# A change to a kernel

A Trainium2 kernel in raw Bass. Each change is traced through the code before it is run; then its result is given, and at the end why.

## The inputs

From the reference program:

~~~python
kernel_name = 'mk_vit_tower_d2_tok_img256_r4_cf2a62'
~~~

The reference program's inputs, by name, type and shape:

~~~text
x: float32 [4, 64, 64, 64]
L0_tok_qkv_w: float32 [192, 64]
L0_tok_qkv_b: float32 [192]
L0_tok_proj_w: float32 [64, 64]
L0_tok_proj_b: float32 [64]
L0_attn_W_qkv: float32 [192, 64]
L0_attn_W_proj: float32 [64, 64]
L0_attn_b_proj: float32 [64]
L0_attn_temperature: float32 [1]
L0_ffn_route_id: int32 [64]
L0_ffn_Wi: float32 [128, 64]
L0_ffn_bi: float32 [128]
L0_ffn_Wr: float32 [2, 16, 128, 128]
L0_ffn_br: float32 [2, 16, 128]
L0_ffn_Ws: float32 [2, 1, 128, 128]
L0_ffn_bs: float32 [2, 1, 128]
L0_ffn_Wo: float32 [64, 128]
L0_ffn_bo: float32 [64]
L1_attn_Wqkv: float32 [64, 192]
L1_attn_bqkv: float32 [192]
L1_ffn_weight: float32 [1, 8, 64, 64]
L1_ffn_proj_w: float32 [8, 64]
L1_ffn_proj_b: float32 [8]
L1_ffn_scale: float32 [1, 1, 64]
~~~

## The kernel

This version passes the check below. Parts that the changes do not touch are left out, as marked.

~~~python
from contextlib import ExitStack
import numpy as np
import concourse.bass as bass
from concourse import mybir
F32 = mybir.dt.float32
BF16 = mybir.dt.bfloat16
I32 = mybir.dt.int32
ALU = mybir.AluOpType
ACT = mybir.ActivationFunctionType
AX = mybir.AxisListType
P = 128
B, H, W, C = 4, 64, 64, 64
NH, HD = 8, 8
TOK = B * H * W
TILES = TOK // P
WIN = 8
QP = 4
NQ = QP * QP
HALF = 3
KS = QP + 2 * HALF
NKL = KS * KS
NKT = WIN * WIN
NC = W // QP
GUARD = 16
# ... lines 25 to 30 left out
TINY = 2.0 ** -126
# ... lines 32 to 46 left out
def shape_tables():
# ... lines 48 to 54 left out
    wpos = np.arange(WIN * W)
    pos = np.where((d < half)[:, None], (wpos // WIN % WIN)[None, :], (wpos % WIN)[None, :])
    ang = (pos.astype(np.float32) * f[:, None]).astype(np.float32)
    cos, sin = np.cos(ang), np.sin(ang) * np.where(d % 2 == 0, -1.0, 1.0)[:, None]
    scale = np.where(use < 2, np.float32(HD ** -0.5), np.float32(1.0))[:, None]
    t["cos"] = (cos * scale).astype(np.float32)
    t["sin"] = (sin * scale).astype(np.float32)
    own = (np.arange(P)[:, None] == np.arange(P)[None, :] + 2 * HD) & (use < 2)[None, :]
    t["key_shift"] = own.astype(np.float32)
    t["head_row"] = (use[:, None] == np.arange(2)[None, :]).astype(np.float32)
    t["top_rows"] = ((np.arange(P) % 32)[:, None, None] == 2 * np.arange(4)[None, :, None] + (np.arange(P) // C)[None, None, :]).astype(np.float32)
    row = np.arange(P)
    t["q_mask"] = ((row % C // HD)[:, None] == np.arange(NH)[None, :]).astype(np.float32)
    t["ones_h"] = np.broadcast_to(np.arange(4)[:, None] == np.arange(32)[None, :] // HD, (P, 4, 32)).astype(np.float32)
    t["head_mask"] = ((row % 32 // HD)[:, None] == np.arange(4)[None, :]).astype(np.float32)
    keys = np.zeros((2, C, 8, KS, KS), np.float32)
# ... lines 71 to 77 left out
    t["key_rows"] = keys.reshape(P, 8, NKL)[:, :, order].reshape(P, 8 * NKL)
    edge = np.zeros((STRIPS, 2, 8, KS, KS), np.float32)
# ... lines 80 to 83 left out
    t["edge"] = np.tile(edge.reshape(STRIPS, 2, 8, NKL)[:, :, :, order].reshape(STRIPS, 2, 8 * NKL), (B, 1, 1))
    far = np.abs(np.arange(KS)[:, None] - HALF - np.arange(QP)[None, :]) > HALF
    mask = np.zeros((2, C, NH, QP, QP), np.float32)
# ... lines 87 to 90 left out
    mask = mask.reshape(P, P)
    t["m_init"], t["q_rows"] = np.ascontiguousarray(mask.T), -mask
    i = np.arange(P, dtype=np.float64)
    t["decay"] = np.where(i[None, :] >= i[:, None], ALPHA ** -(i[:, None] + 1), 0.0).astype(np.float32)
    t["decay_q"] = np.tile((ALPHA ** (i + 1) / np.sqrt(C))[None, :], (P, 2)).astype(np.float32)
    keep = (np.arange(TOK // 256) % STRIPS != STRIPS - 1).astype(np.float32)
    t["keep"] = np.repeat(np.stack([keep, keep * np.float32(ALPHA ** P)])[None], P, 0)
    half, part, lane = np.arange(P) // 64, np.arange(P) % 64 // 16, np.arange(P) % 16 // NG
    t["part_mask"] = ((part[:, None, None] == np.arange(3)[None, :, None]) & (lane[:, None, None] == np.arange(2)[None, None, :])).astype(np.float32).reshape(P, 6)
    spread = np.zeros((P, 4, P), np.float32)
    group, line = np.arange(P) % 4, gate_line() // NG
    for n in range(4):
        spread[C + 32 * half + 2 * (4 * group + n) + line, n, np.arange(P)] = 1
    t["spread"] = spread.reshape(P, 4 * P)
    t["half_sum"] = (np.arange(P)[:, None] % C == np.arange(C)[None, :]).astype(np.float32)
    t["lane_sum"] = (np.arange(P)[:, None] % 32 == np.arange(32)[None, :]).astype(np.float32)
    t["decay_k"] = (ALPHA ** (P - 1 - i))[:, None].astype(np.float32)
    return t
def build(nc, a, out):
    ctx = ExitStack()
    with ctx:
        def sb(name, shape, dt=F32):
            return ctx.enter_context(nc.sbuf_tensor(name, shape, dt))
        def sem(name):
            return ctx.enter_context(nc.semaphore(name))
        bank = {n: ctx.enter_context(nc.psum_tensor("ps_" + n, [P, 512], F32)) for n in ("T", "J1", "AV", "OT")}
# ... lines 117 to 129 left out
        w_kq2, w_v2, w_p2, bias2 = sb("w_kq2", [P, P]), sb("w_v2", [P, C]), sb("w_p2", [P, C]), sb("bias2", [P, C])
        temp, head_mask = sb("temp", [P, 1]), sb("head_mask", [P, 4])
        w_i, b_i = sb("w_i", [P, HID]), sb("b_i", [P, 1])
        experts = sb("experts", [P, NLAY, NEXP + 1, HID + 1])
        shared = sb("shared", [P, NLAY, HID + 1])
        w_o, b_o = sb("w_o", [P, C]), sb("b_o", [P, C])
        w_qT, w_kT, w_qk3, w_v3 = sb("w_qT", [P, P]), sb("w_kT", [P, P]), sb("w_qk3", [P, P]), sb("w_v3", [P, C])
        w_gate, b_gate = sb("w_gate", [P, P]), sb("b_gate", [P, 1])
        w_parts, part_mask = sb("w_parts", [P, 16, 2, 2, 32], BF16), sb("part_mask", [P, 6])
        spread_f, spread = sb("spread_f", [P, 4 * P]), sb("spread", [P, 4 * P], BF16)
        lane_sum_f, lane_sum = sb("lane_sum_f", [P, 32]), sb("lane_sum", [P, 2, 32], BF16)
        half_sum_f, half_sum, scale_bc = sb("half_sum_f", [P, C]), sb("half_sum", [P, C], BF16), sb("scale_bc", [P, C])
        route_i, route_f, route_ok, route_x = sb("route_i", [1, 64], I32), sb("route_f", [1, 64]), sb("route_ok", [1, 64]), sb("route_x", [1, 64], I32)
        minus_half = sb("minus_half", [P, 4])
        zeros = sb("zeros", [C, 4 * C])
        xT = sb("xT", [P, 2, 512])
        t_cos, t_sin, rot = sb("t_cos", [P, 512]), sb("t_sin", [P, 512]), sb("rot", [P, 2, 512])
        prob1, rec1, aT1 = sb("prob1", [P, 4, 512]), sb("rec1", [P, 256]), sb("aT1", [P, 512])
        top1, top1_T = sb("top1", [P, 4, 32]), sb("top1_T", [P, P], BF16)
        tile_a, tile_b = sb("tile_a", [P, 2, 1024]), sb("tile_b", [P, 2, 1024])
        q_block, v_patch = tile_a, tile_b[0:NKL, :, :].rearrange("k a (p c) -> k a p c", c=C)
        key_st, key_patch, key_rows = sb("key_st", [P, 2, KS * W + 8]), sb("key_patch", [P, 2, 8 * NKL]), sb("key_rows", [P, 2, 8 * NKL])
# ... lines 152 to 157 left out
        kpad, q_sb, v_sb = sb("kpad", [C, 2, QP * W]), sb("q_sb", [P, 2, 256]), sb("v_sb", [P, 2, 2, C])
# ... lines 159 to 164 left out
        hidT = sb("hidT", [P, 3, 256])
        w_exp = sb("w_exp", [P, NLAY, HID + 1])
        ud3, kd3, v3, sd3 = sb("ud3", [P, 256]), sb("kd3", [P, 2, P]), sb("v3", [P, 2, C]), sb("sd3", [P, 2, P])
        state = sb("state", [P, 4, C])
        xs = sb("xs", [P, 256], BF16)
# ... lines 170 to 177 stand in the diff
        q_d = nc.dram_tensor("q_d", (NSTRIP, P, P), F32, kind="Internal").ap()
        o_v = out.rearrange("b (t p) c -> p (b t) c", p=P)
        s_w = sem("weights_loaded")
        s_later = sem("later_weights_loaded")
        s_shared = sem("shared_expert_made")
        s_qk = sem("query_key_product")
# ... lines 184 to 187 left out
        s_placed = sem("gate_weights_placed")
        s_gate_w = sem("gate_weights_in")
        s_clear = sem("gate_rows_cleared")
# ... lines 191 to 193 left out
        def times(count, most=None):
            if isinstance(count, int):
                return max(min(count, most) if most else count, 0) + 1
            return count + 1
# ... lines 198 to 204 left out
        L = named("pre", "stats", "mv", "veps", "rstd", "minus_mean", "shift", "xn", "xT_ps", "xT_sb", "kq_ps", "v_ps", "k_sb", "q_sb", "v_sb", "stored0", "stored1",
                  "padded", "biased")
        FF = named("ffn", "stats", "mv", "veps", "rstd", "xn", "xT_ps", "xT_sb", "w_in", "hid_ps", "hid_sb", "biased", "out_ps", "h_done")
        RT = named("ret", "stats", "mv", "veps", "rstd", "xn", "xT_ps", "xT_sb", "uv_ps", "ud", "v", "kd", "s_ps", "sd", "state", "out_ps", "h_done")
        BN = named("bin", "stats", "mv", "veps", "rstd", "xn", "xs", "g_ps", "gates", "x_ps", "xg", "x_in0", "x_in1", "w_ps", "sign", "clip",
# ... lines 210 to 214 left out
        k_tok = [tile_a[:, par, :].rearrange("k (w n) -> k w n", w=WIN) for par in range(2)]
        v_tok = [tile_b[:, par, :].rearrange("k (p s h e) -> k p s h e", p=4, s=2, h=4) for par in range(2)]
# ... lines 217 to 256 left out
        def pairs(eng, part, end=1):
            part(0, 0)
            part(0, 1)
            with eng.Fori(1, NT // 2 - end) as j:
                part(j, 0)
                part(j, 1)
            for j in range(NT // 2 - end, NT // 2):
                part(j, 0)
                part(j, 1)
# ... lines 266 to 269 left out
        NT = TOK // 512
        NS = TOK // 256
        def value_rows(i, group):
            first, n = ((0, QP), (1, 3), (NC - 1, 3))[group]
            src = v_d[bass.ds(i * (QP * W) + GUARD + first, NC), :]
            return bass.AP(src.tensor, src.offset, [[W * C, KS], [NC * C, n], [1, NC * C]])
# ... lines 276 to 280 left out
        def _(sp):
# ... lines 282 to 284 left out
            later = [(q_mask[:, :], a["q_mask"]), (ones_h[:, :, :], a["ones_h"]), (q_rows[:, :], a["q_rows"]), (m_sb[:, :], a["m_init"]),
                     (decay[:, :], a["decay"]), (decay_q[:, :], a["decay_q"]), (key_rows[:, 0, :], a["key_rows"]),
                     (key_rows[:, 1, :], a["key_rows"]), (decay_k[:, :], a["decay_k"]), (w_kq2[:, :], a["w_kq2"]), (w_v2[:, :], a["w_v2"]),
                     (w_p2[:, :], a["w_p2"]), (head_mask[:, :], a["head_mask"]), (bias2[:, :], a["b_p2"].broadcast_to((P, C))), (temp[:, :], a["temp"].broadcast_to((P, 1))),
                     (w_i[:, :], a["w_i"]), (b_i[:, :], a["b_i"]), (shared[:, :, :], a["shared"]), (w_o[:, :], a["w_o"]),
                     (b_o[:, :], a["b_o"].broadcast_to((P, C))), (w_qT[:, :], a["w_qT"]), (w_kT[:, :], a["w_kT"]), (w_v3[:, :], a["w_v3"]),
                     (w_gate[:, :], a["w_gate"]), (b_gate[:, :], a["b_gate"]), (part_mask[:, :], a["part_mask"]), (spread_f[:, :], a["spread"]),
                     (lane_sum_f[:, :], a["lane_sum"]), (half_sum_f[:, :], a["half_sum"]), (scale_bc[:, :], a["scale"].broadcast_to((P, C))), (route_i[:, :], a["route"]), (keep[:, :, :], a["keep"]),
# ... lines 293 to 299 left out
            x_in(0, 0)
            for dst, src in loads:
                sp.dma_start(dst, src).then_inc(s_w, 16)
            for n, (dst, src) in enumerate(later):
# ... lines 304 to 309 stand in the diff
            sp.wait_ge(s_const, NCONST)
            for at in (0, FLAT - EDGES):
                sp.dma_start(k_d[:, at:at + EDGES], zeros[:, 0:EDGES]).then_inc(L["padded"], 16)
                sp.dma_start(v_d[at:at + EDGES, :].rearrange("n c -> (n c)").rearrange("(p n) -> p n", p=C), zeros[:, 0:EDGES]).then_inc(L["padded"], 16)
            def store_rows(m, par):
# ... lines 315 to 318 left out
                sp.wait_ge(L["q_sb"], times(m + 1))
                settle(sp)
                sp.dma_start(q_d[bass.ds(m, 1), :, :].rearrange("t (x c) n -> c (t x) n", c=C),
                             q_sb[C:P, par, :].rearrange("c (a n) -> c a n", n=P)).then_inc(L["stored%d" % par], 16)
# ... lines 323 to 328 left out
            def keys_in(i, par):
# ... lines 330 to 334 left out
                for x in range(2):
                    sp.dma_start(key_st[rows_of(x), par, :], k_d[:, bass.ds(i * (QP * W) + GUARD - 8 + 8 * x, KS * W + 8)]).then_inc(T2["k_in%d" % par], 16)
            def edge_in(i, par):
                sp.wait_ge(T2["scores"], credited((i - 1) * 2))
                settle(sp)
                sp.dma_start(key_rows[EDGE[0]:C + EDGE[1] + 1, par, :], a["edge"][bass.ds(i, 1), :, :].rearrange("a x n -> (a x) n")).then_inc(T2["edge_in%d" % par], 16)
# ... lines 341 to 348 left out
            def strip(j, par):
                i = j * 2 + par
                flat = isinstance(i, int)
# ... lines 352 to 361 left out
            def weights_in(i):
                sp.wait_ge(FF["hid_sb"], times(i * 3))
                settle(sp)
                e = sp.value_load(route_x[0:1, bass.ds(i, 1)], min_val=0, max_val=NEXP)
                sp.dma_start(w_exp[:, :, :], experts[:, :, bass.ds(e, 1), :].rearrange("p l a n -> p l (a n)")).then_inc(FF["w_in"], 16)
# ... lines 367 to 370 left out
            def spread_in(g, par):
                sp.wait_ge(BN["xg"], times(g + 1))
                sp.wait_ge(BN["w_ps"], times((g - 1) * 8))
                for half in range(2):
                    for part in range(3):
                        at = C * half + 16 * part
                        sp.dma_start(x_parts[par][at:at + 16, :], xg[rows_of(half), :]).then_inc(BN["x_in%d" % par], 16)
            def strips(j, par):
                if not isinstance(j, int) or j < NS:
                    weights_in(j)
                p, g = inside(j - 7), inside(j - 4)
# ... lines 382 to 391 stand in the diff
        def _(gp):
            fills = [(tile_b[:, :, :], 0.0), (top1[:, :, :], 0.0), (ones_32[:, :, :], 0.0),
                     (ones_32[0:C, 0, 0:HD], 1.0), (ones_32[0:C, 1, HD:2 * HD], 1.0), (ones_32[C:P, 0, 2 * HD:3 * HD], 1.0),
                     (ones_32[C:P, 1, 3 * HD:4 * HD], 1.0), (experts[:, :, NEXP:NEXP + 1, :], 0.0), (xnp[:, :, :], 0.0), (xn_fg[:, :, :], 0.0),
                     (xn_r[:, :, :], 0.0), (xn_r[:, :, C:C + 1], 1.0), (kd3[:, :, :], 0.0), (minus_half[:, :], -0.5), (zeros[:, :], 0.0),
                     (kpad[:, :, :], 0.0), (state[:, :, :], 0.0), (w_parts[:, :, :, :, :], 0.0)]
# ... lines 398 to 401 left out
            for n, (dst, value) in enumerate(fills):
                if n:
                    gp.wait_ge(s_const, n)
                gp.memset(dst, value).then_inc(s_const, 1)
            gp.wait_ge(s_const, NCONST)
            def tok_turned(i, par):
                gp.wait_ge(T1["sin_in"], times(i + 1))
                settle(gp)
                gp.tensor_tensor(t_sin[:, :], t_sin[:, :], sin[:, :], ALU.mult).then_inc(T1["sin_mul"], 1)
                gp.wait_ge(T1["sin_mul"], times(i + 1))
                gp.wait_ge(T1["cos_mul"], times(i + 1))
                gp.wait_ge(T1["scores"], times(i - 1))
                settle(gp)
                gp.tensor_tensor(rot[:, par, :], t_cos[:, :], t_sin[:, :], ALU.add).then_inc(T1["rope"], 1)
            for i in range(6):
                tok_turned(i, i % 2)
            gp.wait_ge(s_later, 16 * NLATER)
            gp.tensor_tensor(shared[:, :, 0:HID], shared[:, :, 0:HID],
                             ident[:, :].rearrange("p (a n) -> p a n", a=1).broadcast_to((P, NLAY, P)), ALU.add).then_inc(s_shared, 1)
            gp.wait_ge(s_shared, 1)
            for l in range(NLAY):
                tok_turned(6 + l, l % 2)
                if l:
# ... lines 425 to 431 stand in the diff
            def patches(buf, part):
                v = buf
                near = bass.AP(v.tensor, v.offset + 8 + 4 * part, [list(v.ap[0]), [1, 4], [NC, QP * KS]])
                far = bass.AP(v.tensor, v.offset + 9 + 4 * part, [list(v.ap[0]), [1, 4], [NC - 2, 2], [W, KS], [NC, 3]])
                return near, far
            def inv_std(name, q, i):
                _, _, veps, rstd = ln_sb[name]
                gp.wait_ge(q["veps"], times(i + 1))
                gp.tensor_tensor(rstd[:, :], veps[:, :], minus_half[:, 0:veps.shape[1]], ALU.pow).then_inc(q["rstd"], 1)
            def pre_std(m):
                gp.wait_ge(L["xn"], times(m * 2))
                inv_std("pre", L, m)
                _, _, _, rstd = ln_sb["pre"]
                gp.wait_ge(L["rstd"], times(m + 1))
                gp.wait_ge(L["minus_mean"], times(m + 1))
                settle(gp)
                gp.tensor_tensor(shift[:, :], minus_mean[:, :], rstd[:, :], ALU.mult).then_inc(L["shift"], 1)
# ... lines 449 to 451 left out
            def bias_rows(m):
                gp.wait_ge(L["xn"], times((m + 1) * 2))
                settle(gp)
                gp.tensor_tensor(h[:, bass.ds(m * 2, 2), :], h[:, bass.ds(m * 2, 2), :],
                                 bias2[:, :].rearrange("p (a c) -> p a c", a=1).broadcast_to((P, 2, C)), ALU.add).then_inc(L["biased"], 1)
            def strip_patches(i, pair, par, part):
                own = slice(4 * part, 4 * (part + 1))
                gp.wait_ge(T2["q_in%d" % par], times((pair + 1) * 16))
                gp.wait_ge(T2["scores"], credited((i - 1) * 2 - 1 + part))
                settle(gp)
                gp.tensor_tensor(q_block[:, par, :].rearrange("c (p h q) -> c p h q", h=NH, q=NQ)[:, own, :, :],
                                 q_st[:, par, :].rearrange("c (p a q) -> c p a q", a=1, q=NQ)[:, own, :, :].broadcast_to((P, 4, NH, NQ)),
                                 q_mask[:, :].rearrange("c (a h e) -> c a h e", a=1, e=1).broadcast_to((P, 4, NH, NQ)),
                                 ALU.mult).then_inc(T2["q_block"], 1)
                gp.wait_ge(T2["k_in%d" % par], times((pair + 1) * 32))
                settle(gp)
                keys = key_patch[:, par, :].rearrange("c (p n) -> c p n", p=8)[:, own, :]
                near, far = patches(key_st[:, par, :], part)
                gp.tensor_copy(keys[:, :, 0:QP * KS], near).then_inc(T2["k_patch"], 1)
                gp.tensor_copy(keys[:, :, QP * KS:NKL].rearrange("c p (b r w) -> c p b r w", b=2, r=KS), far).then_inc(T2["k_patch"], 1)
            def front():
                for m in range(LEAD + 1):
                    norm_and_bias(m)
                gp.wait_ge(T1["scores"], times(NT))
# ... lines 476 to 478 left out
            def strip(j, par):
                i = j * 2 + par
                m = made(j, par)
                nxt = not isinstance(i, int) or i + 2 < NS
                if nxt:
                    strip_patches(i + 2, j + 1, par, 0)
                if not isinstance(m, int) or m < NS:
                    pre_std(m)
                if nxt:
                    strip_patches(i + 2, j + 1, par, 1)
                if not isinstance(m, int) or m < NS:
# ... lines 490 to 500 stand in the diff
                    inv_std("bin", BN, b)
                if e is not None:
                    inv_std("ffn", FF, e)
                    gp.wait_ge(FF["xn"], times((e + 1) * 2))
                    settle(gp)
                    gp.tensor_tensor(h[:, bass.ds(e * 2, 2), :], h[:, bass.ds(e * 2, 2), :],
# ... lines 507 to 512 stand in the diff
            pe.sem_inc(T2["scores"], CREDIT)
            pe.sem_inc(T2["av_done"], CREDIT)
            for stage in (FF, RT, BN):
                for signal in stage.values():
# ... lines 517 to 521 left out
            for _ in range(3):
                pe.matmul(s_tok[0][:, :], tile_b[:, 0, 0:P], tile_b[:, 0, 0:512], start=True, stop=True)
            pe.wait_ge(s_w, 16 * NFIRST)
            pe.wait_ge(s_const, NFIRST_CONST)
            pe.matmul(bank["AV"][:, 0:C], b_v1[:, :], w_p1[:, :], start=True, stop=True).then_inc(s_bias, 1)
# ... lines 527 to 535 left out
            def tok_keys(i, par):
                pe.wait_ge(T1["rope"], times(i + 1))
                settle(pe)
                for half, name in enumerate(("T", "J1")):
                    at = slice(256 * half, 256 * (half + 1))
                    pe.matmul(bank[name][:, at], key_shift[:, :], rot[:, par, at], start=True, stop=True).then_inc(T1["k_ps"], 1)
# ... lines 542 to 598 left out
            def tok_project(i):
                pe.wait_ge(T1["attn_out"], times(i + 1))
                pe.wait_ge(T1["v_sb"], times((min(i + 3, NT) if isinstance(i, int) else i + 3) * 4))
# ... lines 602 to 658 left out
            def pre_keys(m, par, added):
                pe.wait_ge(L["k_sb"], times(m))
                pe.wait_ge(L["q_sb"], times(m))
# ... lines 662 to 727 left out
            def project(i, taken):
                pe.wait_ge(L["k_sb"], times(taken))
                pe.wait_ge(L["q_sb"], times(taken))
# ... lines 731 to 774 left out
            pe.matmul(bank["AV"][:, C:C + P], w_qT[:, :], w_kT[:, :], start=True, stop=True).then_inc(s_qk, 1)
            def strips(j, par):
# ... lines 777 to 804 left out
                if q is not None:
                    if isinstance(q, int) and q == 0:
                        pe.wait_ge(BN["xg"], times(2))
# ... lines 808 to 812 left out
                if f is not None or g is not None:
                    if f is not None:
                        pe.wait_ge(FF["xn"], times((f + 1) * 2))
# ... lines 816 to 820 left out
                    pe.wait_ge(FF["xT_sb"], times(j - 1))
# ... lines 822 to 824 left out
                    mm.then_inc(FF["xT_ps"], 1)
# ... lines 826 to 833 left out
                if f is not None or g is not None:
                    pe.wait_ge(FF["xT_sb"], times(turns))
                    if f is not None:
                        pe.wait_ge(FF["h_done"], times(f))
# ... lines 838 to 840 left out
                    if f is not None:
                        pe.matmul(bank["J1"][:, 0:256], w_i[0:C, :], xfgT[0:C, :], start=True, stop=True).then_inc(FF["hid_ps"], 1)
                    if g is not None:
                        pe.matmul(bank["T"][:, 0:256], w_gate[C:P, :], xfgT[C:P, :], start=True, stop=True).then_inc(BN["g_ps"], 1)
                if r is not None:
                    pe.wait_ge(RT["xn"], times((r + 1) * 2))
                    pe.wait_ge(RT["h_done"], times(r))
# ... lines 848 to 850 left out
                    mm.then_inc(RT["xT_ps"], 1)
                if f is not None:
                    pe.wait_ge(FF["w_in"], times((f + 1) * 16))
                    pe.wait_ge(FF["hid_sb"], times(f * 3 + 1))
                    settle(pe)
                    pe.matmul(bank["J1"][:, 0:256], w_exp[:, 0, 0:HID], hidT[:, 0, :], start=True, stop=True).then_inc(FF["hid_ps"], 1)
                if q is not None:
                    signed(q, 2)
# ... lines 859 to 865 stand in the diff
                    for t in range(2):
                        mm = pe.matmul(bank["OT"][:, 256 + t * C:256 + (t + 1) * C], xrT[:, t * P:(t + 1) * P], w_v3[:, :], start=True, stop=True)
                    mm.then_inc(RT["uv_ps"], 1)
                if p is not None:
                    pe.wait_ge(BN["ysum"], times(p + 1))
                    pe.wait_ge(BN["ys"], times(p))
                    pe.wait_ge(FF["xT_sb"], times(turns))
# ... lines 873 to 875 left out
                    for t in range(2):
                        for x in range(2):
                            mm = pe.matmul(bank["T"][:, 256 + t * C:256 + (t + 1) * C], ysum[:, 256 * x + t * P:256 * x + (t + 1) * P], half_sum[:, :],
# ... lines 879 to 884 left out
                if f is not None:
                    pe.wait_ge(FF["hid_sb"], times(f * 3 + 2))
                    settle(pe)
                    pe.matmul(bank["J1"][:, 0:256], w_exp[:, 1, 0:HID], hidT[:, 1, :], start=True, stop=True).then_inc(FF["hid_ps"], 1)
                if g is not None:
                    if q is not None:
# ... lines 891 to 897 stand in the diff
                    mm.then_inc(BN["x_ps"], 1)
                if r is not None:
                    pe.wait_ge(RT["ud"], times(r + 1))
                    pe.wait_ge(RT["v"], times(r + 1))
                    pe.wait_ge(RT["kd"], times((r + 1) * 2))
# ... lines 903 to 907 left out
                    mm.then_inc(RT["s_ps"], 1)
# ... lines 909 to 912 left out
                if f is not None:
                    pe.wait_ge(FF["hid_sb"], times(f * 3 + 3))
                    settle(pe)
                    for t in range(2):
                        mm = pe.matmul(bank["J1"][:, t * C:(t + 1) * C], hidT[:, 2, t * P:(t + 1) * P], w_o[:, :], start=True, stop=True)
                    mm.then_inc(FF["out_ps"], 1)
                if g is not None:
                    pe.wait_ge(BN["xg"], times(g + 1))
                if q is not None:
                    weights(7, par, unit(7, par))
                if r is not None:
                    pe.wait_ge(RT["sd"], times(r + 1))
                    pe.wait_ge(RT["state"], times((r + 1) * 2))
                    settle(pe)
                    for t in range(2):
                        pe.matmul(bank["OT"][:, 256 + t * C:256 + (t + 1) * C], sd3[:, t, :], v3[:, t, :], start=True, stop=False)
                        mm = pe.matmul(bank["OT"][:, 256 + t * C:256 + (t + 1) * C], ud3[:, t * P:(t + 1) * P], state[:, 2 * par + t, :], start=False, stop=True)
# ... lines 930 to 936 stand in the diff
                    signed(q, 6)
                if n is not None:
                    weights(0, 1 - par, ring(8, par))
            staggered(pe, strips)
        @block.scalar
        def _(act):
# ... lines 943 to 958 left out
            def tok_keys(i, par):
                act.wait_ge(T1["scores"], times(i - 1))
                for half, name in enumerate(("T", "J1")):
# ... lines 962 to 966 left out
            def tok(j, par):
                i = j * 2 + par
                last = isinstance(i, int)
                act.wait_ge(T1["top_ps"], times(i + 1))
                act.activation(top1_T[:, :], s_tok[3][:, 0:P], ACT.Copy, scale=-1.0).then_inc(T1["top_sb"], 1)
                more = not last or i + 1 < NT
# ... lines 973 to 989 left out
            def pre_norm(m):
                _, mv, _, rstd = ln_sb["pre"]
# ... lines 992 to 994 left out
                for t in range(2):
                    act.activation(xn[:, t, :], h[:, bass.ds(m * 2 + t, 1), :].rearrange("p a c -> p (a c)"), ACT.Identity,
                                   bias=shift[:, t:t + 1], scale=rstd[:, t:t + 1]).then_inc(L["xn"], 1)
# ... lines 998 to 1013 left out
            def front():
                act.wait_ge(T1["h_done"], times(NT))
# ... lines 1016 to 1022 left out
                act.wait_ge(T1["av_done"], times(NT))
# ... lines 1024 to 1063 left out
            def strips(j, par):
# ... lines 1065 to 1071 left out
                if p is not None:
                    act.wait_ge(BN["y_part"], times(p * 4 + 4))
                    act.wait_ge(BN["y_ps"], times(p))
                    act.activation(ysum[:, :], bank["AV"][:, :], ACT.Copy).then_inc(BN["ysum"], 1)
                if f is not None or g is not None:
                    act.wait_ge(FF["xT_ps"], times(j))
                    act.activation(xfgT[:, :], bank["T"][:, 0:256], ACT.Copy).then_inc(FF["xT_sb"], 1)
# ... lines 1079 to 1083 left out
                if f is not None:
                    act.wait_ge(FF["hid_ps"], times(f * 3 + 1))
                    act.activation(hidT[:, 0, :], bank["J1"][:, 0:256], ACT.Relu, bias=b_i[:, 0:1]).then_inc(FF["hid_sb"], 1)
                if r is not None:
                    act.wait_ge(RT["xT_ps"], times(r + 1))
                    act.activation(xrT[:, :], bank["OT"][:, 0:256], ACT.Copy).then_inc(RT["xT_sb"], 1)
                if q is not None:
                    sign(3)
                if f is not None:
                    act.wait_ge(FF["hid_ps"], times(f * 3 + 2))
                    act.activation(hidT[:, 1, :], bank["J1"][:, 0:256], ACT.Relu, bias=w_exp[:, 0, HID:HID + 1]).then_inc(FF["hid_sb"], 1)
                if q is not None:
                    sign(4)
                if r is not None:
                    act.wait_ge(RT["ud"], times(r + 1))
                    act.activation(v3[:, :, :], bank["OT"][:, 256:384].rearrange("p (t c) -> p t c", t=2), ACT.Copy).then_inc(RT["v"], 1)
                if q is not None:
                    sign(5)
                if f is not None:
                    act.wait_ge(FF["hid_ps"], times(f * 3 + 3))
                    act.activation(hidT[:, 2, :], bank["J1"][:, 0:256], ACT.Relu, bias=w_exp[:, 1, HID:HID + 1]).then_inc(FF["hid_sb"], 1)
# ... lines 1105 to 1109 left out
        def _(dve):
            def moments(name, q, i, src):
                stats, mv, veps, _ = ln_sb[name]
                n = stats.shape[1]
                for t in range(n):
                    dve.bn_stats(stats[:, t, :], src(t)).then_inc(q["stats"], 1)
# ... lines 1116 to 1120 left out
                dve.tensor_scalar(veps[:, :], mv[:, :, 1], EPS, None, ALU.add).then_inc(q["veps"], 1)
            def normalize(name, q, i, src, dst, turned, count):
                _, mv, _, rstd = ln_sb[name]
                dve.wait_ge(q["rstd"], times(i + 1))
                dve.wait_ge(turned, times(count))
                for t in range(mv.shape[1]):
# ... lines 1127 to 1130 left out
                    dve.tensor_scalar(d, s, mv[:, t, 0:1], rstd[:, t:t + 1], ALU.subtract, ALU.mult).then_inc(q["xn"], 1)
# ... lines 1132 to 1138 left out
            dve.tensor_copy(bias1[:, :], bank["AV"][:, 0:C]).then_inc(s_bias, 1)
            dve.wait_ge(s_bias, 2)
            def routes():
# ... lines 1142 to 1146 left out
                dve.scalar_tensor_tensor(out=route_ok[:, :], in0=route_i[:, :], scalar=float(NEXP), in1=route_ok[:, :], op0=ALU.is_lt, op1=ALU.mult).then_inc(s_route, 1)
                dve.wait_ge(s_route, 2)
                dve.scalar_tensor_tensor(out=route_f[:, :], in0=route_i[:, :], scalar=-float(NEXP), in1=route_ok[:, :], op0=ALU.add, op1=ALU.mult).then_inc(s_parts, 1)
                dve.wait_ge(s_parts, 2)
                dve.tensor_scalar(route_x[:, :], route_f[:, :], float(NEXP), None, ALU.add).then_inc(s_route, 1)
            def tok_rope(i, par):
                dve.wait_ge(T1["qk_ps"], times(i + 1))
                dve.wait_ge(T1["rope"], times(i))
                dve.scalar_tensor_tensor(out=t_cos[:, :], in0=bank["T"][:, :], scalar=b_qk[:, 0:1], in1=cos[:, :], op0=ALU.add, op1=ALU.mult).then_inc(T1["cos_mul"], 1)
            def tok_rows(i):
                dve.wait_ge(T1["proj"], times(i + 1))
                settle(dve)
                dve.tensor_tensor(rows(i * 4, 4), bank["OT"][:, 0:256].rearrange("p (t c) -> p t c", t=4),
                                  bias1[:, :].rearrange("p (a c) -> p a c", a=1).broadcast_to((P, 4, C)), ALU.add).then_inc(T1["h_done"], 1)
            def tok_normalize(i):
                dve.wait_ge(T1["av_done"], times(i + 1))
                dve.reciprocal(rec1[:, :], bank["AV"][:, 256:512]).then_inc(T1["rec_done"], 1)
                dve.wait_ge(T1["rec_done"], times(i + 1))
                dve.wait_ge(T1["proj"], times(i))
                dve.tensor_tensor(aT1[:, 0:256].rearrange("r (y p x) -> r p y x", y=WIN, p=4),
                                  bank["AV"][:, 0:256].rearrange("r (p y x) -> r p y x", p=4, y=WIN),
                                  rec1[:, :].rearrange("r (p y x) -> r p y x", p=4, y=WIN), ALU.mult).then_inc(T1["attn_out"], 1)
# ... lines 1169 to 1192 left out
            def pre_moments(m):
                dve.wait_ge(L["shift"], times(m))
                moments("pre", L, m, row(m * 2))
                dve.tensor_scalar(minus_mean[:, :], ln_sb["pre"][1][:, :, 0], -1.0, None, ALU.mult).then_inc(L["minus_mean"], 1)
            def pre_queries(m, pair, par):
                dve.wait_ge(L["kq_ps"], times(m + 1))
                dve.wait_ge(L["stored%d" % par], times(pair * 48))
                dve.tensor_scalar(q_sb[C:P, par, :].rearrange("c (p r w) -> c p r w", p=16, r=QP),
                                  bank["J1"][C:P, 256:512].rearrange("c (r w p) -> c p r w", p=16, r=QP),
                                  temp[C:P, :], float(HD ** -0.5), ALU.mult, ALU.mult).then_inc(L["q_sb"], 1)
# ... lines 1203 to 1208 left out
            def weigh(i):
# ... lines 1210 to 1214 left out
                for hd in range(4):
                    src, own = bank["AV"][:, hd * P:(hd + 1) * P], head_mask[:, hd:hd + 1]
                    if hd == 0:
                        dve.tensor_scalar(aT1[:, 0:P], src, own, None, ALU.mult).then_inc(T2["picked"], 1)
                    else:
                        dve.wait_ge(T2["picked"], times(i * 4 + hd))
                        settle(dve)
                        dve.scalar_tensor_tensor(out=aT1[:, 0:P], in0=src, scalar=own, in1=aT1[:, 0:P], op0=ALU.mult, op1=ALU.add).then_inc(T2["picked"], 1)
# ... lines 1223 to 1225 left out
                dve.tensor_tensor(aT1[:, 0:P], aT1[:, 0:P], rec2[:, :], ALU.mult).then_inc(T2["attn_out"], 1)
            def residual(i):
                dve.wait_ge(L["biased"], times(i + 1))
                dve.wait_ge(T2["proj"], times(i + 1))
                dve.tensor_tensor(rows(i * 2, 2), bank["J1"][:, 0:128].rearrange("p (t c) -> p t c", t=2), rows(i * 2, 2), ALU.add).then_inc(T2["h_done"], 1)
# ... lines 1231 to 1239 left out
            def strip(j, par):
# ... lines 1241 to 1243 left out
                more = not isinstance(nxt, int) or nxt < NS
                first, last = isinstance(i, int) and i == 0, isinstance(i, int) and i == NS - 1
# ... lines 1246 to 1254 left out
                    pre_queries(m, j + 2 + par, 1 - par)
                weigh(i)
            strips_ahead(dve, front, strip)
            residual(NS - 1)
# ... lines 1259 to 1291 stand in the diff
                if q is not None:
                    dve.wait_ge(BN["w_ps"], times(q * 8 + 2))
                    dve.wait_ge(BN["y_part"], times(q * 4 - 1))
                    dve.tensor_scalar(sgn[:, 1, :], unit(1, par)[:, :], -TINY, TINY, ALU.max, ALU.min).then_inc(BN["clip"], 1)
                if r is not None:
                    normalize("ret", RT, r, row(r * 2), lambda t: xn_r[:, t, 0:C], RT["xT_ps"], r)
                    dve.wait_ge(RT["s_ps"], times(r))
                    dve.wait_ge(RT["xn"], times((r + 1) * 2))
                    dve.tensor_scalar(kd3[:, 0, 0:C + 1], xn_r[:, 0, 0:C + 1], decay_k[:, :], None, ALU.mult).then_inc(RT["kd"], 1)
                    dve.tensor_scalar(kd3[:, 1, 0:C + 1], xn_r[:, 1, 0:C + 1], decay_k[:, :], keep[:, 0, bass.ds(r, 1)], ALU.mult, ALU.mult).then_inc(RT["kd"], 1)
                if b is not None:
                    dve.wait_ge(RT["out_ps"], times(b + 1))
                    dve.tensor_tensor(rows(b * 2, 2), bank["OT"][:, 256:384].rearrange("p (t c) -> p t c", t=2), rows(b * 2, 2), ALU.add).then_inc(RT["h_done"], 1)
                if g is not None:
                    dve.wait_ge(BN["g_ps"], times(g + 1))
                    dve.wait_ge(BN["xg"], times(g))
                    dve.tensor_scalar(gates[:, :], bank["T"][:, 0:256], b_gate[:, 0:1], 0.0, ALU.add, ALU.is_gt).then_inc(BN["gates"], 1)
                if b is not None:
                    dve.wait_ge(RT["h_done"], times(b + 1))
                    settle(dve)
                    moments("bin", BN, b, row(b * 2))
                if e is not None:
                    moments("ffn", FF, e, row(e * 2))
                if r is not None:
                    dve.wait_ge(RT["uv_ps"], times(r + 1))
                    dve.tensor_tensor(ud3[:, :], bank["OT"][:, 0:256], decay_q[:, :], ALU.mult).then_inc(RT["ud"], 1)
                if p is not None:
                    dve.wait_ge(BN["y_ps"], times(p + 1))
                    dve.wait_ge(BN["y"], times(p))
                    dve.tensor_tensor(ys[:, :, :], bank["T"][:, 256:256 + 2 * C].rearrange("p (t c) -> p t c", t=2),
                                      scale_bc[:, :].rearrange("p (a c) -> p a c", a=1).broadcast_to((P, 2, C)), ALU.mult).then_inc(BN["ys"], 1)
                if e is not None:
                    normalize("ffn", FF, e, row(e * 2), lambda t: xn_fg[:, t, 0:C], FF["xT_ps"], turns)
                if b is not None:
                    normalize("bin", BN, b, row(b * 2), lambda t: xn_fg[:, t, C:P], FF["xT_ps"], turns)
                if g is not None:
# ... lines 1328 to 1330 left out
                    dve.tensor_tensor(xg[:, :].rearrange("r (n t) -> r n t", n=4), ring(5, par)[:, :].rearrange("r (n t) -> r n t", n=4),
                                      gates[:, :].rearrange("r (a t) -> r a t", a=1).broadcast_to((P, 4, 256)), ALU.mult).then_inc(BN["xg"], 1)
                if p is not None:
                    dve.wait_ge(BN["ys"], times(p + 1))
                    dve.wait_ge(BN["stored"], times(p * 16))
                    dve.tensor_tensor(yo[:, :, :], ys[:, :, :], rows(p * 2, 2), ALU.add).then_inc(BN["y"], 1)
                if r is not None:
                    dve.wait_ge(RT["s_ps"], times(r + 1))
                    dve.wait_ge(RT["state"], times(r * 2))
                    dve.scalar_tensor_tensor(out=state[:, 2 * par + 1, :], in0=state[:, 2 * par, :], scalar=float(ALPHA ** P),
                                             in1=bank["OT"][:, 384:384 + C], op0=ALU.mult, op1=ALU.add).then_inc(RT["state"], 1)
                    dve.tensor_tensor(sd3[:, :, :], bank["OT"][:, 0:256].rearrange("p (t n) -> p t n", t=2),
                                      decay[:, :].rearrange("p (a n) -> p a n", a=1).broadcast_to((P, 2, P)), ALU.mult).then_inc(RT["sd"], 1)
                    dve.wait_ge(RT["state"], times(r * 2 + 1))
                    settle(dve)
                    dve.scalar_tensor_tensor(out=state[:, (2 * par + 2) % 4, :], in0=state[:, 2 * par + 1, :], scalar=keep[:, 1, bass.ds(r, 1)],
                                             in1=bank["OT"][:, 384 + C:512], op0=ALU.mult, op1=ALU.add).then_inc(RT["state"], 1)
                if f is not None:
                    dve.wait_ge(FF["out_ps"], times(f + 1))
                    dve.wait_ge(FF["biased"], times(f + 1))
                    settle(dve)
                    dve.tensor_tensor(rows(f * 2, 2), bank["J1"][:, 0:128].rearrange("p (t c) -> p t c", t=2), rows(f * 2, 2), ALU.add).then_inc(FF["h_done"], 1)
# ... lines 1353 to 1360 stand in the diff
NCONST = 18
def _with_bias(w, b):
    return np.concatenate([w, b[None, :]], 0)
def kernel(x, L0_tok_qkv_w, L0_tok_qkv_b, L0_tok_proj_w, L0_tok_proj_b, L0_attn_W_qkv, L0_attn_W_proj, L0_attn_b_proj,
# ... lines 1365 to 1370 left out
    arr["x"] = np.tile(n(x).reshape(TOK // 512, WIN, W // WIN, WIN, C).transpose(0, 4, 2, 1, 3).reshape(TOK // 512, C, WIN * W), (1, 2, 1))
# ... lines 1372 to 1374 left out
    arr["w_qk"] = np.concatenate([w[order].T, w[order ^ 1].T])
# ... lines 1376 to 1378 left out
    arr["b_v1"] = _with_bias(np.repeat(b[2 * C:, None], P, 1), np.ones(P, np.float32))
    rows = np.zeros((4, 2, 2, HD, 2, C), np.float32)
    per_head = n(L0_tok_proj_w).T.reshape(2, 4, HD, C).transpose(1, 0, 2, 3)
    rows[:, :, 0, :, 0], rows[:, :, 1, :, 1] = per_head, per_head
    arr["w_p1_rows"] = rows.reshape(P, 2, C)
    w = n(L0_attn_W_qkv)
    arr["w_kq2"], arr["w_v2"] = np.concatenate([w[C:2 * C], w[:C]]).T, w[2 * C:].T
    arr["w_p2"] = np.tile(n(L0_attn_W_proj).T, (2, 1))
    arr["b_p2"] = n(L0_attn_b_proj).reshape(1, C)
    arr["temp"] = n(L0_attn_temperature).reshape(1, 1)
    arr["w_i"], arr["b_i"] = n(L0_ffn_Wi).T, n(L0_ffn_bi).reshape(HID, 1)
    wr, br, ws, bs = n(L0_ffn_Wr), n(L0_ffn_br), n(L0_ffn_Ws), n(L0_ffn_bs)
    arr["experts"] = np.concatenate([wr.transpose(3, 0, 1, 2), br.transpose(2, 0, 1)[..., None]], 3)
    arr["shared"] = np.concatenate([ws[:, 0].transpose(2, 0, 1), bs[:, 0].T[..., None]], 2)
    arr["w_o"], arr["b_o"] = n(L0_ffn_Wo).T, n(L0_ffn_bo).reshape(1, C)
    arr["route"] = n(L0_ffn_route_id).reshape(1, -1)
# ... lines 1395 to 1398 left out
    arr["b_gate"] = n(L1_ffn_proj_b)[gate_line() % NG].reshape(P, 1)
    arr["w_bin"] = np.repeat(n(L1_ffn_weight)[0].reshape(NG, 2, 16, 2, C).transpose(1, 3, 0, 2, 4).reshape(2, 1, 16, -1), 4, 1).reshape(P, -1)
    arr["scale"] = n(L1_ffn_scale).reshape(1, C)
# ... lines 1402 to 1412 left out
~~~

## The check

Each version is built for the chip and then run in the instruction-level simulator with its race detector on. The run must end, and the outputs must be finite and agree with the reference within bounds. A version can fail by a data race, a semaphore race, a deadlock, NaN or inf, wrong values, a read of memory that it has not written, or a refusal by the build. The simulator fills memory that was never written with NaN and refuses most reads of bytes that still belong to an earlier tile.

## Change 1, to the kernel above

~~~diff
--- before.py
+++ after.py
@@ -170,8 +170,8 @@
         gates, xg = sb("gates", [P, 256]), sb("xg", [P, 1024], BF16)
         sgn = prob1[:, :, :].bitcast(BF16)
         x_parts = [tile_a[:, :, :].rearrange("p a n -> p (a n)").bitcast(BF16), tile_b[:, :, :].rearrange("p a n -> p (a n)").bitcast(BF16)]
-        w_bin, w_rest = key_patch[:, :, :].rearrange("p a n -> p (a n)")[:, 0:1024], key_rows[:, :, :].rearrange("p a n -> p (a n)")[:, 0:1024]
-        w_high, w_mid, w_low = rot[:, 0, :].bitcast(BF16), rot[:, 1, :].bitcast(BF16), q_sb[:, :, :].rearrange("p a n -> p (a n)").bitcast(BF16)
+        w_bin, w_rest = key_patch[:, :, :].rearrange("p a n -> p (a n)")[:, 0:1024], key_st[:, :, :].rearrange("p a n -> p (a n)")[:, 0:1024]
+        w_high, w_mid, w_low = xg[:, :], hidT[:, :, :].rearrange("p a n -> p (a n)")[:, 0:512].bitcast(BF16), q_sb[:, :, :].rearrange("p a n -> p (a n)").bitcast(BF16)
         ysum, ys, yo = sb("ysum", [P, 512], BF16), sb("ys", [P, 2, C]), sb("yo", [P, 2, C])
         k_d = nc.dram_tensor("k_d", (C, FLAT), F32, kind="Internal").ap()
         v_d = nc.dram_tensor("v_d", (FLAT, C), F32, kind="Internal").ap()
@@ -304,6 +304,7 @@
                 sp.dma_start(dst, src).then_inc(s_later, 16)
                 if n % 8 == 7 and n < 24:
                     x_in(n // 8 + 1, (n // 8 + 1) % 2)
+            sp.dma_start(w_bin, a["w_bin"]).then_inc(s_gate_w, 16)
             with sp.Fori(2, NT // 2) as j:
                 x_in(j * 2, 0)
                 x_in(j * 2 + 1, 1)
@@ -382,10 +383,10 @@
                 if p is not None:
                     store(p)
                 if g is not None:
+                    if isinstance(g, int) and g == 0:
+                        sp.wait_ge(s_clear, 4)
                     spread_in(g, par)
             sp.wait_ge(T2["h_done"], times(NS))
-            sp.dma_start(w_bin, a["w_bin"]).then_inc(s_gate_w, 16)
-            sp.wait_ge(s_clear, 4)
             staggered(sp, strips)
             sp.wait_ge(BN["stored"], times(16 * NS))
         @block.gpsimd
@@ -425,7 +426,39 @@
                     gp.wait_ge(s_prep, l)
                 gp.tensor_tensor(experts[:, l, :, :], experts[:, l, :, :],
                                  shared[:, l, :].rearrange("p (a n) -> p a n", a=1).broadcast_to((P, NEXP + 1, HID + 1)), ALU.add).then_inc(s_prep, 1)
-            with gp.Fori(4, NT // 2) as j:
+            def gate_weights(n):
+                if n == 0:
+                    gp.tensor_copy(spread[:, :], spread_f[:, :]).then_inc(s_placed, 1)
+                if n == 1:
+                    gp.tensor_copy(lane_sum[:, 0, :], lane_sum_f[:, :]).then_inc(s_placed, 1)
+                    gp.tensor_scalar(lane_sum[:, 1, :], lane_sum_f[:, :], 1.0 / TINY, None, ALU.mult).then_inc(s_placed, 1)
+                    gp.tensor_copy(half_sum[:, :], half_sum_f[:, :]).then_inc(s_placed, 1)
+                if n == 2:
+                    gp.wait_ge(s_gate_w, 16)
+                    gp.tensor_copy(w_high, w_bin).then_inc(s_placed, 1)
+                if n == 3:
+                    gp.wait_ge(s_placed, 5)
+                    gp.tensor_tensor(w_rest, w_bin, w_high, ALU.subtract).then_inc(s_placed, 1)
+                if n == 4:
+                    gp.wait_ge(s_placed, 6)
+                    gp.tensor_copy(w_mid, w_rest).then_inc(s_placed, 1)
+                if n == 5:
+                    gp.wait_ge(s_placed, 7)
+                    gp.tensor_tensor(w_low, w_rest, w_mid, ALU.subtract).then_inc(s_placed, 1)
+                if 6 <= n < 12:
+                    gp.wait_ge(s_placed, n + 2)
+                    lane, part = (n - 6) % 2, (n - 6) // 2
+                    src = (w_high, w_mid, w_low)[part].rearrange("p (n h o) -> p n h o", n=16, h=2)
+                    own = part_mask[:, n - 6:n - 5]
+                    dst = w_parts[:, :, :, lane, :]
+                    if part == 0:
+                        gp.tensor_scalar(dst, src, own, None, ALU.mult).then_inc(s_placed, 1)
+                    else:
+                        gp.scalar_tensor_tensor(out=dst, in0=src, scalar=own, in1=dst, op0=ALU.mult, op1=ALU.add).then_inc(s_placed, 1)
+            for n in range(12):
+                tok_turned(8 + n, n % 2)
+                gate_weights(n)
+            with gp.Fori(10, NT // 2) as j:
                 tok_turned(j * 2, 0)
                 tok_turned(j * 2 + 1, 1)
             gp.wait_ge(s_prep, NLAY)
@@ -490,11 +523,11 @@
                     bias_rows(m)
             strips_ahead(gp, front, strip)
             gp.wait_ge(T2["h_done"], times(NS))
-            for n, (tile, at) in enumerate(((tile_a, 32), (tile_a, 96), (tile_b, 32), (tile_b, 96))):
-                if n:
-                    gp.wait_ge(s_clear, n)
-                gp.memset(tile[at:at + 32, :, :], 0.0).then_inc(s_clear, 1)
-            gp.wait_ge(s_clear, 4)
+            def clear_rows():
+                for n, (tile, at) in enumerate(((tile_a, 32), (tile_a, 96), (tile_b, 32), (tile_b, 96))):
+                    if n:
+                        gp.wait_ge(s_clear, n)
+                    gp.memset(tile[at:at + 32, :, :], 0.0).then_inc(s_clear, 1)
             def strips(j, par):
                 e, f, b = (inside(j - k) for k in (0, 1, 3))
                 if b is not None:
@@ -507,6 +540,8 @@
                                      b_o[:, :].rearrange("p (a c) -> p a c", a=1).broadcast_to((P, 2, C)), ALU.add).then_inc(FF["biased"], 1)
                 if f is not None:
                     inv_std("ret", RT, f)
+                if isinstance(j, int) and j == 2:
+                    clear_rows()
             staggered(gp, strips)
         @block.tensor
         def _(pe):
@@ -859,7 +894,7 @@
                     weights(4, par, unit(4, par))
                 if r is not None:
                     if isinstance(r, int) and r == 0:
-                        pe.wait_ge(s_qk, 3)
+                        pe.wait_ge(s_qk, 2)
                     pe.wait_ge(RT["xT_sb"], times(r + 1))
                     settle(pe)
                     pe.matmul(bank["OT"][:, 0:256], w_qk3[:, :], xrT[:, :], start=True, stop=True)
@@ -891,7 +926,7 @@
                         signed(q, 4)
                     pe.wait_ge(BN["xs"], times(g + 1))
                     if isinstance(g, int) and g == 0:
-                        pe.wait_ge(s_placed, 3)
+                        pe.wait_ge(s_placed, 4)
                     settle(pe)
                     for m in range(4):
                         mm = pe.matmul(ring(5, par)[:, m * 256:(m + 1) * 256], spread[:, m * P:(m + 1) * P], xs[:, :], start=True, stop=True)
@@ -930,7 +965,7 @@
                     mm.then_inc(RT["out_ps"], 1)
                 if n is not None:
                     if isinstance(n, int) and n == 0:
-                        pe.wait_ge(s_placed, 13)
+                        pe.wait_ge(s_placed, 14)
                         pe.wait_ge(s_clear, 4)
                     pe.wait_ge(BN["x_in%d" % (1 - par)], times((n + 1 + par) * 48))
                 if q is not None:
@@ -1259,33 +1294,6 @@
             dve.wait_ge(T2["h_done"], times(NS))
             def add_rows(i, ps, q):
                 dve.tensor_tensor(rows(i * 2, 2), bank[ps][:, 0:128].rearrange("p (t c) -> p t c", t=2), rows(i * 2, 2), ALU.add).then_inc(q["h_done"], 1)
-            def gate_weights(j):
-                if j == 0:
-                    dve.tensor_copy(spread[:, :], spread_f[:, :]).then_inc(s_placed, 1)
-                    dve.tensor_copy(lane_sum[:, 0, :], lane_sum_f[:, :]).then_inc(s_placed, 1)
-                    dve.tensor_scalar(lane_sum[:, 1, :], lane_sum_f[:, :], 1.0 / TINY, None, ALU.mult).then_inc(s_placed, 1)
-                    dve.tensor_copy(half_sum[:, :], half_sum_f[:, :]).then_inc(s_qk, 1)
-                    dve.wait_ge(s_qk, 2)
-                    dve.tensor_copy(w_qk3[:, :], bank["AV"][:, C:C + P]).then_inc(s_qk, 1)
-                    dve.wait_ge(s_gate_w, 16)
-                    dve.tensor_copy(w_high, w_bin).then_inc(s_placed, 1)
-                    dve.wait_ge(s_placed, 4)
-                    dve.tensor_tensor(w_rest, w_bin, w_high, ALU.subtract).then_inc(s_placed, 1)
-                if j == 1:
-                    dve.wait_ge(s_placed, 5)
-                    dve.tensor_copy(w_mid, w_rest).then_inc(s_placed, 1)
-                    dve.wait_ge(s_placed, 6)
-                    dve.tensor_tensor(w_low, w_rest, w_mid, ALU.subtract).then_inc(s_placed, 1)
-                if j in (2, 3, 4):
-                    for lane in range(2):
-                        dve.wait_ge(s_placed, 7 + 2 * (j - 2) + lane)
-                        dst = w_parts[:, :, :, lane, :]
-                        src = (w_high, w_mid, w_low)[j - 2].rearrange("p (n h o) -> p n h o", n=16, h=2)
-                        own = part_mask[:, 2 * (j - 2) + lane:2 * (j - 2) + lane + 1]
-                        if j == 2:
-                            dve.tensor_scalar(dst, src, own, None, ALU.mult).then_inc(s_placed, 1)
-                        else:
-                            dve.scalar_tensor_tensor(out=dst, in0=src, scalar=own, in1=dst, op0=ALU.mult, op1=ALU.add).then_inc(s_placed, 1)
             def strips(j, par):
                 e, f, r, b, g, q, p = (inside(j - k) for k in (0, 1, 2, 3, 4, 6, 7))
                 turns = min(max(j, 0), NSTRIP + 3) if isinstance(j, int) else j
@@ -1353,8 +1361,9 @@
                     dve.wait_ge(FF["h_done"], times(f + 1))
                     settle(dve)
                     moments("ret", RT, f, row(f * 2))
-                if isinstance(j, int):
-                    gate_weights(j)
+                if isinstance(j, int) and j == 0:
+                    dve.wait_ge(s_qk, 1)
+                    dve.tensor_copy(w_qk3[:, :], bank["AV"][:, C:C + P]).then_inc(s_qk, 1)
             staggered(dve, strips)
 NFIRST, NLATER, NFIRST_CONST = 12, 33, 7
 NSTRIP = TOK // 256
~~~

### Trace

1. Hunks in order.
- Aliases: `w_rest` moves from `key_rows` to `key_st`, `w_high` from `rot` to `xg`, `w_mid` from `rot` to `hidT`. `w_bin` stays in `key_patch`, `w_low` in `q_sb`.
- SP: the `w_bin` DMA (`s_gate_w`) moves before the token loop. The `s_clear` wait moves to the first `spread_in`.
- GpSimd: `gate_weights(n)` is interleaved with `tok_turned(8..19)`, and its Fori starts at 10. `clear_rows` moves to strip j == 2.
- PE: `s_qk` 3 becomes 2, `s_placed` 3 becomes 4, `s_placed` 13 becomes 14.
- DVE: `gate_weights` goes away. The `w_qk3` copy stays at j == 0, behind `s_qk` 1.

2. Sizes of the views. `w_bin` takes 1024 of 2·8·100 = 1600 floats. `key_st` has 2·(10·64+8) = 1296 floats, so 1024 fit. `xg` is exactly 1024 bf16. `hidT` flattened has 768 floats; 512 of them give 1024 bf16. `q_sb` has 512 floats, which give 1024 bf16. The split "p (n h o)" with n=16, h=2 leaves o=32, which matches `w_parts[:, :, :, lane, :]`. No new tensor is allocated.

3. Does the token loop still cover each tile once? NT = 16384/512 = 32. The calls are 0..5, then 6 and 7 (`w_exp[:, 1, ...]` shows two layers), then 8..19, then the Fori from 10 to 15, giving 20..31. The parity `n % 2` for 8+n is right. Nothing is skipped or doubled.

4. `s_placed` by hand. n=0 gives 1. n=1 gives 2, 3, 4. n=2 gives 5. n=3 waits 5 and gives 6. n=4 waits 6 and gives 7. n=5 waits 7 and gives 8. n=6 waits n+2 = 8 and gives 9, and so on until n=11 waits 13 and gives 14. PE waits 4 before `spread` and 14 before the first `weights`; both totals are reachable. All increments come from GpSimd alone. Value 4 covers spread, both lane_sum copies and half_sum, if they finish in queue order; the Trainium skill describes each Q7 core taking instruction N+1 only after its share of N, and completion needs all eight, so the order holds.

5. Read-after-write inside the chain. The skill's GPSIMD page warns that consecutive Pool instructions are no barrier between cores. Here `w_high` is read at n=3 after wait 5, `w_rest` at n=4 after 6, `w_mid` at n=5 after 7, and `w_low` at n=10 after wait 12. `dst` is read back at n=8 after wait 10. Every dependency has its wait. The zero fill of `w_parts` is closed by `gp.wait_ge(s_const, NCONST)`.

6. Are the inputs of the chain loaded? `spread_f`, `lane_sum_f`, `half_sum_f` and `part_mask` are in `later`, and `gp.wait_ge(s_later, 16 * NLATER)` precedes. `w_bin` is guarded by `gp.wait_ge(s_gate_w, 16)`, the full count of a single DMA.

7. Could that wait close a cycle? SP issues `w_bin` after `x_in(1..3)` and before `Fori(2, NT // 2)`. GpSimd reaches n=2 only after `tok_turned(10)`, whose input is issued later on SP than `w_bin`. So SP has passed the DMA already and does not need gate_weights to reach it. No cycle.

8. Are the borrowed buffers free in the token phase? `key_patch` is next written by `strip_patches`, on GpSimd itself, long after `gp.wait_ge(s_placed, 8)` proved the last read of `w_bin` and `w_rest`. `key_st` is next written by `keys_in` on SP. The waits of `keys_in` are left out, but the queries stored before it need `L["q_sb"]`, hence `kq_ps`, hence `xn`, hence `shift` from GpSimd, which comes after the gate work on that queue. That chain orders the DMA.

9. `q_sb` is written by DVE in `pre_queries`, after `L["kq_ps"]`. The normalization on ACT uses `shift`, made on GpSimd after gate step 11. The last reader of `w_low` is step 11, whose own increment GpSimd does not wait on; `tok_turned(20..31)` follows, each with `sin_mul` waits on later work of the same in-order queue. A later completion implies the earlier one, so the read is over.

10. DVE first writes `xg` in the strips at g=0, and ACT's Relu first writes `hidT` at f=0. Both follow `T2["h_done"]`, so both follow the front. Whether any left-out line uses `hidT` or `key_st` as scratch in the token phase is not visible; no printed line does. `rot` and `key_rows` are no longer borrowed, which matters since `rot` is live at that time.

11. `clear_rows` at j == 2. The rows 32..63 and 96..127 of both tiles overlap the spread rows 32..47 and 96..111, so clearing must come before spreading. g = j-4 is 0 at j=4, and SP then does `sp.wait_ge(s_clear, 4)` before the first `x_parts` write. Is j an integer there? The removed DVE code needed integer j through 4, and PE tests `isinstance(g, int) and g == 0`, so the prologue reaches it. Against old readers: `gp.wait_ge(T2["h_done"], times(NS))` remains ahead. PE's `s_clear` 4 wait remains too. The memsets wait only on each other, so no cycle arises.

12. `s_qk`: PE's matmul gives 1, DVE waits 1, copies and gives 2, and PE waits 2 at r=0 (j=2). One of the former three increments was half_sum, now in `s_placed`. Its reader on PE at p=0 is j=7, behind the 4 and 14 waits. `bank["AV"]` is read at j=0 on DVE, before the q stage at j=6 writes it, and PE has passed `s_qk` 2 by then.

13. Legality on GpSimd. All operands are SBUF, none PSUM. `w_qk3`, which reads PSUM, stays on DVE. `tensor_scalar` and `scalar_tensor_tensor` with a [P,1] fp32 scalar are new there. The Trainium skill does not say that Pool takes `scalar_tensor_tensor`; nothing printed forbids it, so this remains a residual risk. Numerically the masked multiply-add into bf16 is exact, because each row belongs to one part and lane. 2^126 fits bf16.

14. Weighing. No printed count or ordering fails. The riskiest new access is the early use of `q_sb` and `key_st` as scratch, closed by `gp.wait_ge(s_placed, n + 2)` and by the chain through `L["shift"]`. Remaining doubts are unseen token-phase uses of `hidT` or `key_st`, and the Pool form of `scalar_tensor_tensor`. The forecast is that the version will pass.

Verdict before the run: it passes the check (chance of passing: 80 in 100).

### Result

The version was refused by the build.

~~~text
ValueError: I-1130: Engine Pool is invalid for TensorScalarPtr instruction. Must be DVE. A scalar_tensor_tensor runs only on the Vector engine (DVE), and the compiler refuses the program. Use nc.vector.scalar_tensor_tensor
  line 1420, in kernel: build(nc, aps, o)
  line 392, in build: @block.gpsimd
  line 460, in _: gate_weights(n)
  line 457, in gate_weights: gp.scalar_tensor_tensor(out=dst, in0=src, scalar=own, in1=dst, op0=ALU.mult, op1=ALU.add).then_inc(s_placed, 1)
~~~

## Trying a fix

The message refuses `gp.scalar_tensor_tensor` in `gate_weights`: it becomes a TensorScalarPtr that Pool cannot run. Step 13 kept this only as a residual risk. The calls with n=6 and n=7 take the `part == 0` branch, so n=8 is the first to reach the refused `else` branch; n=9 to 11 would follow. The change brought it about by moving the chain from DVE to GpSimd. A repair that keeps the chain on GpSimd has to mask and accumulate with Pool operations. A masked product in scratch, then an add, does so. `w_bin` is spare once n=3 has ended, and its buffer is next written by GpSimd itself. Four extra increments raise the total from 14 to 18, and GpSimd must await the last add before that buffer is used again.

~~~diff
--- before.py
+++ after.py
@@ -435,4 +435,5 @@
                     gp.tensor_copy(half_sum[:, :], half_sum_f[:, :]).then_inc(s_placed, 1)
                 if n == 2:
+                    gp.wait_ge(s_placed, 4)
                     gp.wait_ge(s_gate_w, 16)
                     gp.tensor_copy(w_high, w_bin).then_inc(s_placed, 1)
@@ -447,5 +448,5 @@
                     gp.tensor_tensor(w_low, w_rest, w_mid, ALU.subtract).then_inc(s_placed, 1)
                 if 6 <= n < 12:
-                    gp.wait_ge(s_placed, n + 2)
+                    gp.wait_ge(s_placed, max(n + 2, 2 * n - 6))
                     lane, part = (n - 6) % 2, (n - 6) // 2
                     src = (w_high, w_mid, w_low)[part].rearrange("p (n h o) -> p n h o", n=16, h=2)
@@ -455,5 +456,8 @@
                         gp.tensor_scalar(dst, src, own, None, ALU.mult).then_inc(s_placed, 1)
                     else:
-                        gp.scalar_tensor_tensor(out=dst, in0=src, scalar=own, in1=dst, op0=ALU.mult, op1=ALU.add).then_inc(s_placed, 1)
+                        scratch = w_bin.rearrange("p (n h o) -> p n h o", n=16, h=2)
+                        gp.tensor_tensor(scratch, src, own.rearrange("p (a h o) -> p a h o", a=1, h=1).broadcast_to((P, 16, 2, 32)), ALU.mult).then_inc(s_placed, 1)
+                        gp.wait_ge(s_placed, 2 * n - 5)
+                        gp.tensor_tensor(dst, dst, scratch, ALU.add).then_inc(s_placed, 1)
             for n in range(12):
                 tok_turned(8 + n, n % 2)
@@ -462,4 +466,5 @@
                 tok_turned(j * 2, 0)
                 tok_turned(j * 2 + 1, 1)
+            gp.wait_ge(s_placed, 18)
             gp.wait_ge(s_prep, NLAY)
             def patches(buf, part):
@@ -966,5 +971,5 @@
                 if n is not None:
                     if isinstance(n, int) and n == 0:
-                        pe.wait_ge(s_placed, 14)
+                        pe.wait_ge(s_placed, 18)
                         pe.wait_ge(s_clear, 4)
                     pe.wait_ge(BN["x_in%d" % (1 - par)], times((n + 1 + par) * 48))
~~~

Pool already runs `tensor_tensor` with four-dimensional broadcasts, so the refusal should go. Counts run 8, 9, 10, then 12, 14, 16, 18, each product awaited before its add. The masks are disjoint, so sums stay exact. The wait for 18 closes the reads of `w_low` and scratch. Left-out uses of `hidT` or `key_st` in the token phase remain the main risk. Chance of passing: 72 in 100.

The patched version failed with a data race.

~~~text
RaceCondition: Serialization hazard (Pool instruction with Q7 core 2 writing SBUF partitions 32-47 then Pool instruction with Q7 core 0 writing SBUF partitions 32-47): the earlier instruction is Pool instruction #692 and engine Pool is only synchronized with Pool instructions through #690 when the current instruction issues; two Q7 cores both reading, or both writing, the same 16 SBUF partitions at the same time can corrupt data and hang the Pool engine (seen on trn2 hardware). Make the Pool engine wait for the earlier instruction's completion before it issues the current one.
Earlier instruction:
I-1550 :  PL TensorTensor wait:S[ret_veps]>=3 out=[dt.float32@rstd_ret_set:[[2, 128], [1, 2]]] in=[dt.float32@veps_ret_set:[[2, 128], [1, 2]], dt.float32@minus_half_set:[[4, 128], [1, 2]]] op=AluOpType.pow  update:S[ret_rstd]++1
Current instruction:
[cut]
~~~

### A second try, on top of the first

The build refusal is gone, and a fault of the original change that it hid now shows. The message's Pool TensorTensor waits for `ret_veps` at 3, so it is `inv_std("ret", RT, f)` with f = 1, in strip j == 2. It starts at partition 0, so core 2 writes partitions 32-47. The current instruction is cut, but the printed code makes it the first memset of `clear_rows`, on `tile_a[32:64]`, whose core 0 writes those same partitions. The change moved `clear_rows` directly behind that write. It also removed `gp.wait_ge(s_clear, 4)`, so the memset at 96 has the same hazard with the next full-height instruction. The repair must await the preceding bias add and `rstd` before the first memset, and all four memsets after the last.

~~~diff
--- before.py
+++ after.py
@@ -547,5 +547,8 @@
                     inv_std("ret", RT, f)
                 if isinstance(j, int) and j == 2:
+                    gp.wait_ge(FF["biased"], times(j + 1))
+                    gp.wait_ge(RT["rstd"], times(j))
                     clear_rows()
+                    gp.wait_ge(s_clear, 4)
             staggered(gp, strips)
         @block.tensor
~~~

At j == 2 Pool has issued three FF bias adds and two RT `rstd` writes; with the initial increment these give 4 and 3, which are `times(3)` and `times(2)`. Both waits are therefore reachable, and none depends on the clearing. The final `s_clear` wait covers the memset at 96 before strip 3. The remaining risk is a later fault around the borrowed buffers or the moved clearing, since the checker stops at the first report. Chance of passing: 82 in 100.

The patched version passed the check.

The run confirms that the refusal and the reported Pool hazard are both gone; the patched version was not run on a chip. The patch cures both faults and keeps `gate_weights` and `clear_rows` on GpSimd where the change put them. It gives up some freedom on the Pool queue. No run tested alone the wait for 4, the wait for 18, either new wait before the memsets, or the restored `s_clear` wait.

## Why change 1 failed

The rule that decides the build comes from the message: a `scalar_tensor_tensor` runs only on the Vector engine. Before the change the same operation was `dve.scalar_tensor_tensor(...)`, so its engine protected it.

The second fault has its own rule. A Pool instruction counts its Q7 cores from the start partition of its operand, so two instructions with different starts can put different cores on the same 16 partitions. Where both read those partitions, or both write them, the later one must await the earlier one's completion. Before the change `clear_rows` had no separate body: its memsets stood behind `T2["h_done"]`. DVE's `residual` waits for `L["biased"]` and `T2["proj"]` before it raises that count, so the earlier Pool bias adds and the `strip_patches` after them were complete. A wait for all four memsets then stood before `staggered(gp, strips)`.

On a chip. The build refuses this version, so no program exists and nothing reaches a chip.

The trace in hindsight. Step 13 went wrong. It singled out `scalar_tensor_tensor` on Pool, wrote that "nothing printed forbids it", and filed it as a residual risk, which amounts to passing a new instruction on the absence of a rule. The printed code offered a warning: every visible `scalar_tensor_tensor` before the change is on `dve`, while the visible GpSimd arithmetic is `tensor_tensor`. That is evidence, not proof, and it deserved more weight than a closing doubt.

Step 11 missed the second fault. It compared the memsets with old readers, with the spread rows and with a possible cycle, but not with the Pool instructions now just before and after them. "The memsets wait only on each other" was the warning, not a reassurance. Step 5 had recalled that consecutive Pool instructions are no barrier between cores, but applied it only to reads after writes in the gate chain. Step 14's "No printed count or ordering fails" is therefore false: the order between the `rstd` write and the first memset was missing in printed lines.

Steps 4 and 9 hold: each core takes its instructions in order and completion needs all eight, so a later completion does imply the earlier one. Step 8's reading of the wait for 8 is right too, since the n = 5 subtraction makes the count 8. Step 13's remark that each row belongs to one part and lane is slightly off: `part` runs from 0 to 3 while the mask covers 0 to 2, so rows with `part` 3 belong to none. Each row has at most one nonzero mask column, so the sum is still exact.

To carry over. When a change moves work to GpSimd or along its queue, check each instruction kind separately, since `scalar_tensor_tensor` is accepted only on DVE. Then compare the start partitions of Pool instructions that have no completion wait between them: where the starts put different cores on the same 16 partitions, and both instructions read them or both write them, add such a wait, even if they touch different tensors.
